# A change to a kernel

A Trainium2 kernel in raw Bass. Each change is traced through the code before it is run; then its result is given, and at the end why.

## The kernel

This version passes the check below. Parts that the changes do not touch are left out, as marked.

~~~python
from contextlib import ExitStack
import concourse.bass as bass
from concourse import mybir
P = 128
ALU = mybir.AluOpType
ACT = mybir.ActivationFunctionType
AX = mybir.AxisListType
F32 = mybir.dt.float32
BF16 = mybir.dt.bfloat16
I32 = mybir.dt.int32
I16 = mybir.dt.int16
BIG = 1.0e30
EPS = 1e-5
SLOPE = 0.2
HEADS = 8
BJ = 4
BE = P * BJ
SLOTS = 7
AHEAD = 4
BB = 14
SPLITS = 3
SPAN = 5
RAW = SLOTS
LATE = 4
def gnn_kernel(nc, x, src, dst, sage_w, sage_b, Wq, bq, Wk, bk, Wv, bv, Wo, bo, W1, b1, W2, b2,
               bn1_g, bn1_b, bn2_g, bn2_b, out):
    N, D = x.shape
    E = src.shape[0]
    DF = W1.shape[1]
    C = D // HEADS
    KD, KF = D // P, DF // P
    NT = -(-N // P)
    NP = NT * P
    NL = N - (NT - 1) * P
    NB = -(-E // BE)
    EP = NB * BE
    VS = D + HEADS
    RW = D + 2 * HEADS
    BATCH = BB * BE
    KS = NB // BB
    R = BB * HEADS
# ... lines 42 to 44 left out
    LOADS_BEHIND, STORES_BEHIND = 2, 3
    COLS = NB * BJ
    BT = 4
    BN = BT * P
    BATCHES = NT // BT
# ... lines 50 to 56 stand in the diff
    tables = [dram(f"h_table{i}", (NP, D)) for i in range(3)]
    early_tables = [None] + [dram(f"h_early{i}", (NP, D)) for i in range(1, 3)]
    x1_dram = dram("x1_dram", (P, NT, D))
    hln_dram = dram("hln_dram", (NT + LOADS_BEHIND, P, D))
    vs_table = dram("vs_table", (NP, VS))
    hc_dram = dram("hc_dram", (P, NT + STORES_BEHIND, KD * P))
# ... lines 63 to 70 stand in the diff
        def ps(name, shape):
            return ctx.enter_context(nc.psum_tensor(name, shape, F32))
        def sem(name):
            return ctx.enter_context(nc.semaphore(name))
        hN_words, ring_words = NT * D, SLOTS * BJ * VS
        o_se = 32256
        arena_words = 46252
        arena = sb("arena", [P, arena_words])
        h_nodes = arena[:, 0:hN_words].rearrange("p (t d) -> p t d", d=D)
        o_ring = hN_words
        ring = arena[:, o_ring:o_ring + ring_words].rearrange("p (s w) -> p s w", w=VS)
# ... lines 82 to 88 left out
        def place(words):
            of = arena[:, at_word[0]:at_word[0] + words]
# ... lines 91 to 160 left out
        NI = NB + SLOTS
# ... lines 162 to 166 left out
        HB = NB // 2
        o_raw = o_se + 6 * NI + 3 * BE
        raw_i = arena[0:HB, o_raw:o_raw + 4 * BE].bitcast(I32).rearrange("p (k h e) -> p k h e", k=2, h=2)
        raw_f = arena[0:HB, o_raw + 4 * BE:o_raw + 8 * BE].rearrange("p (k h e) -> p k h e", k=2, h=2)
        o_keep = o_raw + 8 * BE
        raw_ends = arena[0:HB, o_keep:o_keep + 8].bitcast(I32).rearrange("p (h c) -> p h c", h=2)
# ... lines 173 to 184 left out
        pads = arena[0:1, o_se + 4 * NI:o_se + 4 * NI + 3 * BE].bitcast(I32).rearrange("a (i e) -> a i e", e=BE)
# ... lines 186 to 191 left out
        bn6 = sb("bn6", [P, KD, NT + STORES_BEHIND, 6])
        raw6 = bn6[:, 1, 0:RAW * BJ, :]
        raw_words = bn6[:, 1, RAW * BJ:NT + STORES_BEHIND, :].rearrange("p t s -> p (t s)")
        raw_mv = raw_words[:, 0:2 * RAW * BJ].rearrange("p (m c) -> p m c", c=2)
        raw_scale, raw_shift = (raw_words[:, (2 + i) * RAW * BJ:(3 + i) * RAW * BJ] for i in range(2))
        bn2 = sb("bn2", [P, NT, 2])
        s_rest = bn6[:].rearrange("p f t s -> p (f t s)")[:, 0:NT * HEADS].rearrange("p (t h) -> p t h", h=HEADS)
        rstd = sb("rstd", [P, NT])
        shift = sb("shift", [P, NT])
# ... lines 201 to 204 left out
        col_of, at = {}, 0
        for name, v, k in (("bo", bo, KD), ("g1", bn1_g, KD), ("b1n", bn1_b, KD), ("g2", bn2_g, KD),
                           ("b2n", bn2_b, KD), ("b2", b2, KD), ("b1", b1, KF)):
            col_of[name] = (at, k, v)
            at += k
        def col(name, k):
# ... lines 211 to 217 stand in the diff
        marks_out = sem("marks_out")
        pads_made = sem("pads_made")
        passed = sem("passed")
        consts_made = sem("consts_made")
        ident_made = sem("ident_made")
# ... lines 223 to 239 left out
        def by_partition(table):
            return table.rearrange("(p t) d -> p t d", t=NT)
# ... lines 242 to 250 left out
        for i, (w, b) in enumerate(((Wq, bq), (Wk, bk), (Wv, bv))):
            setup_dmas.append((w_qkv[:, :, i * D:(i + 1) * D], w.rearrange("(k p) n -> p k n", p=P)))
            setup_dmas.append((b_qkv[:, i * D:(i + 1) * D], b.rearrange("(a d) -> a d", a=1).broadcast_to([P, D])))
        for name, (at, k, v) in col_of.items():
            for i in range(k):
# ... lines 256 to 287 stand in the diff
                act.dma_start(by_partition(early_tables[l])[:, NT - 1, :], zeros[:].bitcast(F32)).then_inc(const_in, 16)
            for to, of in late_dmas:
                act.dma_start(to, of).then_inc(const_in, 16)
        def setup_gpsimd(pool):
            pool.memset(pads[:, 0, :], NP).then_inc(pads_made, 1)
            pool.memset(pads[:, 1, :], -1).then_inc(pads_made, 1)
            pool.memset(pads[:, 2, :], 0).then_inc(pads_made, 1)
# ... lines 295 to 300 left out
            pool.memset(ring[:, :, D:D + 1], 1.0).then_inc(consts_made, 1)
            pool.memset(ones_c, 1.0).then_inc(consts_made, 1)
            pool.iota(starts_c, [[0, 1]], 0, P, allow_small_or_imprecise_dtypes=True).then_inc(consts_made, 1)
            pool.iota(blocks_c, [[1, NI]], -SLOTS, 0, allow_small_or_imprecise_dtypes=True).then_inc(consts_made, 1)
            pool.iota(batch_first[:], [[BB, KS + 1]], 0, 0, allow_small_or_imprecise_dtypes=True).then_inc(consts_made, 1)
        NCONST = 11
        def setup_vector(dve):
            dve.wait_ge(consts_made, NCONST)
# ... lines 309 to 315 stand in the diff
                ins.then_inc(walk_made, 1)
                dve.wait_ge(walk_made, step[0])
            link(dve.tensor_copy(raw_f, raw_i))
            link(dve.tensor_scalar(node_tile, raw_i[:, 1], 7, None, ALU.logical_shift_right))
            link(dve.tensor_scalar(raw_f[:, 1], raw_f[:, 1], float(NT), None, ALU.mult))
            link(dve.scalar_tensor_tensor(raw_f[:, 1], node_tile, float(1 - P * NT), raw_f[:, 1], ALU.mult, ALU.add))
            for k, to in ((0, dst_e[:]), (1, src_e[:, 0:COLS])):
                dve.wait_ge(walk_turned, k + 1)
                for h in range(2):
                    link(dve.tensor_copy(to[:, h * HB * BJ:(h + 1) * HB * BJ].rearrange("p (b j) -> p j b", j=BJ),
                                         banks[:, 2 * k + h, 0:HB * BJ].rearrange("p (j b) -> p j b", j=BJ)))
            assert step[0] == EDGES_TURNED
            dve.wait_ge(walk_turned, 3)
            link(dve.tensor_scalar(cmp_c[0:TC, 0:NB], banks[0:TC, 7, 0:NB], starts_c[0:TC], None, ALU.is_lt))
            link(dve.tensor_reduce(count_c[0:TC], cmp_c[0:TC, 0:NB], AX.X, ALU.add))
            link(dve.tensor_scalar(count_c[0:TC], count_c[0:TC], -1.0, 0.0, ALU.add, ALU.max))
            link(dve.tensor_scalar(cmp_c[0:NT], blocks_c[0:NT], count_c[0:NT], None, ALU.is_ge))
            dve.wait_ge(walk_turned, 5)
            link(dve.tensor_copy(row_f, banks[0:1, 6, 0:TC]))
            link(dve.scalar_tensor_tensor(tile_span[:], row_f[0:1, 1:TC], float(NB), row_f[0:1, 0:NT], ALU.mult, ALU.add))
            dve.wait_ge(walk_turned, 6)
            link(dve.tensor_tensor(need_f, banks[0:1, 5, 0:NI], blocks_c[0:1], ALU.add))
            link(dve.tensor_scalar(need_f, need_f, float(BJ), float(BJ), ALU.mult, ALU.add))
            assert step[0] == WALKED - 1
            dve.tensor_scalar(need[:], need_f, float(BJ), None, ALU.max).then_inc(walk_made, 1)
        EDGES_TURNED = 8
        WALKED = EDGES_TURNED + 9
        def batch_tables_vector(dve):
# ... lines 344 to 366 left out
            link(dve.tensor_tensor(left, one, joined, ALU.mult))
            link(dve.memset(left[:, 0:NB:BB], 0.0))
            link(dve.memset(right, 0.0))
            link(dve.tensor_tensor(right[:, 0:NB - 1], one[:, 0:NB - 1], joined[:, 1:NB], ALU.mult))
            link(dve.memset(right[:, BB - 1:NB:BB], 0.0))
            link(dve.tensor_scalar(run_marks[:], run_marks[:], -1.0, BIG, ALU.add, ALU.mult))
            link(dve.memset(batch_f[:, 0:2], 0.0))
            link(dve.tensor_scalar(batch_f[:, 2:KS + 2], banks[0:1, 5, SLOTS + BB - 1:NI:BB], -1.0, None, ALU.add))
# ... lines 375 to 377 left out
            def per_batch(a):
                return a.rearrange("a (k t) -> a k t", t=1).broadcast_to([1, KS + 1, NT])
            b_from, b_to = per_tile(row_f[0:1, 0:NT]), per_tile(row_f[0:1, 1:NT + 1])
            lo, hi = (unit_f[0:1, i] for i in range(2))
# ... lines 382 to 388 stand in the diff
            link(dve.tensor_tensor(keep_w[:, :, BE], raw_i[:, 0, :, BE - 1], raw_ends[:, :, 3], ALU.is_equal))
            link(dve.tensor_scalar(keep_w, keep_w, -1.0, BIG, ALU.add, ALU.mult))
            for h in range(2):
                link(dve.tensor_scalar(raw_16[:, h, :], raw_f[:, 0, h, :], raw_f[:, 0, h, 0:1], None, ALU.subtract))
            assert step[0] == TABLES
        TABLES = 34
        def batch_tables_scalar(act):
            act.wait_ge(tables_made, TABLES)
            for h in range(2):
                act.dma_start(keep_dram[h * HB * HEADS:(h + 1) * HB * HEADS, :].rearrange("(b q) e -> b q e", q=HEADS),
                              keep_w[:, h, :].rearrange("b (o e) -> b o e", o=1).broadcast_to([HB, HEADS, BE + 2])).then_inc(marks_out, 16)
                act.dma_start(dst16_dram[:, h * HB * BE:(h + 1) * HB * BE].rearrange("a (b e) -> (a b) e", e=BE),
                              raw_16[:, h, :]).then_inc(marks_out, 16)
        def walk_tables_tensor(pe):
# ... lines 403 to 405 left out
            for k in range(2):
                pe.wait_ge(walk_made, (1, 4)[k])
                for h in range(2):
                    for j in range(BJ):
                        last = pe.transpose(banks[:, 2 * k + h, j * HB:(j + 1) * HB], raw_f[:, k, h, j:BE:BJ], ident[0:HB, 0:HB])
                last.then_inc(walk_turned, 1)
            pe.wait_ge(walk_made, EDGES_TURNED)
            pe.matmul(banks[0:TC, 7, 0:NB], ones_row[0:1, 0:TC], dst_e[0:1, 0:COLS:BJ], start=True, stop=True).then_inc(walk_turned, 1)
            pe.matmul(banks[0:1, 4, 0:NB], ident[:, P - 1:P], dst_e[:, BJ - 1:COLS:BJ], start=True, stop=True).then_inc(walk_turned, 1)
            pe.wait_ge(walk_made, EDGES_TURNED + 3)
# ... lines 416 to 422 stand in the diff
        ln_var = sem("ln_var")
        ln_sqrt = sem("ln_sqrt")
        ln_fold = sem("ln_fold")
        ln_done = sem("ln_done")
        pad_zero = sem("pad_zero")
        stored0 = sem("stored0")
        x_tiles = x[0:(NT - 1) * P, :].rearrange("(t p) d -> p t d", p=P)
        def load_x(sp, g):
            t0, t1 = ln_groups[g]
            t1 = min(t1, NT - 1)
            sp.dma_start(h_nodes[:, t0:t1, :], x_tiles[:, t0:t1, :]).then_inc(ln_in[g], 16)
        def norm_x_sync(sp):
            for g in range(1, len(ln_groups)):
# ... lines 436 to 478 stand in the diff
                apart(pool)
                for j in range(BJ):
# ... lines 481 to 523 stand in the diff
        last_stored = [sem(f"last_stored{l}") for l in range(2)]
        LAST_STORES = 16 * (NT // GS + 2)
        LATE_STEPS = LATE + 2
        def late_ends_vector(dve):
            step = [0]
# ... lines 529 to 536 left out
            link(dve.tensor_scalar(late_ids, iota_n[:], float(NT), float(NT - 1), ALU.mult, ALU.add))
# ... lines 538 to 562 left out
        def late_rows_vector(dve, l):
            for b in range(LATE):
                dve.wait_ge(landed[b], since("landed", l, 16 * BJ))
                dve.wait_ge(late_found, l * LATE + b + 1)
                for i in range(2):
                    rows = ring[:, b * BJ + 2 * i:b * BJ + 2 * i + 2, 0:D]
# ... lines 569 to 574 left out
        W = {n: sem(n) for n in TOTAL if n != "landed"}
        landed = [sem(f"landed{s}") for s in range(SLOTS)]
# ... lines 577 to 586 left out
        def gathers(pool, w, width, may_fill):
            def rounds(i2):
                for half in range(2):
                    pool.wait_ge(idx_in[half], i2 * 16 + (w * HALF + 1) * 16)
                    for n in range(RAW if w == 0 and half == 0 and isinstance(i2, int) else 0, BB):
# ... lines 592 to 595 left out
                        for j in range(BJ):
                            pool.indirect_dma_start(ring[:, s * BJ + j, 0:width], None, table,
                                                    bass.IndirectOffsetOnAxis(idx_v[:, half, n * BJ + j:n * BJ + j + 1], 0)
                                                    ).then_inc(landed[s], 16)
# ... lines 600 to 602 left out
        def relay(sp, w):
            if w == 0:
                for half in range(2):
                    load_indices(sp, half, half)
                sp.sem_inc(W["slots_free"], SLOTS)
# ... lines 608 to 610 left out
            def ready(i, s):
                sp.wait_ge(landed[s], since("landed", w, (i + 1) * (16 * BJ)))
                if isinstance(i, int) and i == 0:
                    if w == 0:
                        sp.wait_ge(ln_done, NT + (s + 1) * BJ)
# ... lines 616 to 643 left out
        def base_and_span(dve, w, t):
            b0, b1 = span(dve, t)
            if w > 0 or not isinstance(t, int) or t > 0:
                dve.wait_ge(W["onehot_made"], since("onehot_made", w, (b0 + t) * BJ))
            dve.tensor_scalar(iota_t[:], iota_n[:], tile_base[:, bass.ds(t, 1)], None, ALU.add).then_inc(W["base_moved"], 1)
            return b0, b1
        def onehots(dve, w, t, b0, b1, behind_first=None):
            dve.wait_ge(W["base_moved"], since("base_moved", min(w, 3), t + 1))
            apart(dve)
            def of_block(b):
                for j in range(BJ):
                    dve.wait_ge(W["onehot_used"], since("onehot_used", w, (b + t) * BJ + j + 1))
                    dve.tensor_scalar(onehot[:, j, :], iota_t[:], dst_e[:, bass.ds(b * BJ + j, 1)], None,
                                      ALU.is_equal).then_inc(W["onehot_made"], 1)
            if behind_first is None:
                with dve.Fori(b0, b1 + 1) as b:
                    of_block(b)
            else:
                of_block(b0)
                behind_first()
                with dve.If(b0 < b1):
                    with dve.Fori(b0 + 1, b1 + 1) as b:
                        of_block(b)
        def sage_gpsimd(pool, l):
            if l == 0:
                raw_rows_gpsimd(pool)
                pool.wait_ge(stored0, 16 * len(ln_groups))
            else:
                pool.wait_ge(const_in, CONSTS)
# ... lines 673 to 675 left out
            def may_fill(i, s):
                if l > 0 and isinstance(i, int) and i == 0 and s == LATE:
                    pool.wait_ge(last_stored[l - 1], LAST_STORES)
                pool.wait_ge(W["slots_free"], since("slots_free", l, i * SLOTS + s + 1))
# ... lines 680 to 682 left out
        def sage_tensor(pe, l):
            if l == 0:
                walk_tables_tensor(pe)
                pe.wait_ge(walk_made, WALKED)
                pe.wait_ge(const_in, FIRST_CONSTS)
                pe.sem_inc(W["onehot_used"], BJ)
            else:
                pe.wait_ge(const_in, CONSTS)
                late_rows_tensor(pe, l)
            idle_ps = banks[:, 3 if l < 2 else 7, :]
            def sums(t):
                b0, b1 = span(pe, t)
# ... lines 695 to 745 left out
        def sage_vector(dve, l):
            def means(t):
# ... lines 748 to 750 left out
                dve.reciprocal(small[:, 1:2], small[:, 0:1]).then_inc(W["deg"], 1)
                dve.wait_ge(W["deg"], since("deg", l, 2 * t + 2))
                wait(dve, W["turned"], since("turned", l, t))
                dve.tensor_scalar(mean[:], agg[:, 0:D], small[:, 1:2], None, ALU.mult).then_inc(W["mean_made"], 1)
            def residual(t):
                dve.wait_ge(x_in, 16 * t + 16)
                dve.wait_ge(W["out_done"], since("out_done", l, t + 1))
                dve.tensor_tensor(h_nodes[:, t, :], dense[:, 0:D], x_tile[:], ALU.add).then_inc(W["h_made"], 1)
                dve.wait_ge(W["h_made"], since("h_made", l, t + 1))
                apart(dve)
                dve.bn_stats(stats6, h_nodes[:, t, :]).then_inc(x1_stats, 1)
                dve.wait_ge(x1_stats, 2 * t + 1)
                apart(dve)
                dve.bn_aggr(mean_var, stats6).then_inc(x1_stats, 1)
                dve.wait_ge(x1_stats, 2 * t + 2)
                dve.tensor_scalar(var_eps, mean_var[:, 1:2], EPS, None, ALU.add).then_inc(Q["var"], 1)
            def step(t):
                onehots(dve, l, t, *base_and_span(dve, l, t))
                means(t)
            def last_layer_step(t):
# ... lines 771 to 775 left out
                if there(t):
                    onehots(dve, l, t, *base_and_span(dve, l, t), behind_first=between)
                    means(t)
                else:
# ... lines 780 to 795 stand in the diff
                batch_tables_vector(dve)
                with dve.Fori(GS, 2 * GS) as t:
                    step(t)
                late_ends_vector(dve)
# ... lines 800 to 807 left out
        def sage_scalar(act, l):
            to = by_partition(tables[l + 1]) if l < 2 else x1_dram
            early = by_partition(early_tables[l + 1]) if l < 2 else None
            def own_rows(t):
                wait(act, W["turned"], since("turned", l, t))
                act.activation(h_self[:], h_nodes[:, t, :], ACT.Copy).then_inc(W["self_made"], 1)
# ... lines 814 to 817 left out
            def store(t, n=1):
                act.wait_ge(W["h_made"], since("h_made", l, t + n))
                if l == 2:
                    act.dma_start(to[:, bass.ds(t, n), :], h_nodes[:, bass.ds(t, n), :]).then_inc(W["stored"], 16)
                    return
                if not isinstance(t, int) or t < NT - 1:
                    act.dma_start(early[:, bass.ds(t, n), :], h_nodes[:, bass.ds(t, n), :]).then_inc(W["stored"], 16)
                act.dma_start(to[:, bass.ds(t, n), :], h_nodes[:, bass.ds(t, n), :]).then_inc(last_stored[l], 16)
            def step(t):
# ... lines 827 to 830 left out
                act.activation(h_nodes[:, t, :], dense[:, 0:D], ACT.Relu).then_inc(W["h_made"], 1)
# ... lines 832 to 837 left out
            def root_of(t):
                act.wait_ge(Q["var"], t + 1)
                act.activation(root, var_eps, ACT.Sqrt).then_inc(Q["sqrt"], 1)
# ... lines 841 to 875 left out
        Q = {n: sem(f"q_{n}") for n in ("var", "sqrt", "fold", "h_made", "turned", "lhs_made", "out_done",
                                        "taken", "step", "s_made", "hln_out", "vs_out")}
        stats6, mean_var, var_eps, root, scale1, shift1 = (
            small[:, a:b] for a, b in ((40, 46), (46, 48), (48, 49), (49, 50), (50, 51), (51, 52)))
        def norm_fold_vector(dve, t):
# ... lines 881 to 883 left out
            dve.reciprocal(scale1, root).then_inc(Q["fold"], 1)
            dve.wait_ge(Q["fold"], 2 * t + 1)
            dve.scalar_tensor_tensor(shift1, mean_var[:, 0:1], -1.0, scale1, ALU.mult, ALU.mult).then_inc(Q["fold"], 1)
            dve.wait_ge(Q["fold"], 2 * t + 2)
            apart(dve)
        def norm_scalar(act, t):
            wait(act, Q["turned"], t)
            wait(act, Q["hln_out"], 16 * t)
            act.wait_ge(Q["fold"], 2 * t + 2)
            apart(act)
            act.activation(hln, h_nodes[:, t, :], ACT.Relu, bias=shift1, scale=scale1).then_inc(Q["h_made"], 1)
# ... lines 895 to 915 left out
        def values_out_scalar(act, t):
            act.wait_ge(Q["taken"], t + 1)
            act.wait_ge(Q["s_made"], t + 1)
            act.dma_start(by_partition(vs_table)[:, bass.ds(t, 1), :], vs_tile.rearrange("p (o d) -> p o d", o=1)).then_inc(Q["vs_out"], 16)
        def project_vector(dve, t):
# ... lines 921 to 925 left out
            dve.tensor_tensor(qk[:, 0:D], qk[:, 0:D], qk[:, D:2 * D], ALU.mult).then_inc(Q["step"], 1)
# ... lines 927 to 930 left out
            dve.tensor_scalar(s_node[:, t, :], small[:, 8:8 + HEADS], float(C) ** -0.5, None, ALU.mult).then_inc(Q["step"], 1)
# ... lines 932 to 982 left out
        def attend_gpsimd(pool):
# ... lines 984 to 986 left out
            with pool.Fori(0, KS // 2) as k2:
                for half in range(2):
                    pool.wait_ge(cols_for[half], k2 * 16 + 16)
                    for s in range(BB):
                        pool.wait_ge(G["slot_free"], k2 * (2 * BB) + (half * BB + s + 1))
                        apart(pool)
                        for j in range(BJ):
                            at = (half * BB + s) * BJ + j
                            pool.indirect_dma_start(v_ring[:, at, 0:VS], None, vs_table,
                                                    bass.IndirectOffsetOnAxis(idx_v[:, half, s * BJ + j:s * BJ + j + 1], 0)
                                                    ).then_inc(landed_v[half * 2 + s // SLOTS], 16)
# ... lines 998 to 1048 left out
        def attend_tensor(pe):
# ... lines 1050 to 1053 left out
            def scores(k, c, half):
                s0, s1 = CHUNKS[c]
                for s in range(s0, s1):
                    for g in range(BJ):
                        at = (s - s0) * BE + g * P
# ... lines 1059 to 1153 left out
            def weigh(k):
                t0, t1 = tiles_of_batch(pe, k)
# ... lines 1156 to 1164 left out
                _, b1 = unit(pe, k, t0)
# ... lines 1166 to 1172 left out
                with pe.If(t1 > t0):
                    with pe.Fori(t0 + 1, t1 + 1) as t:
                        b0, b1 = unit(pe, k, t)
# ... lines 1176 to 1196 left out
        def attend_scalar(act):
# ... lines 1198 to 1214 left out
            def scores_in(k):
                for half in range(2):
                    act.wait_ge(landed_v[k % 2 * 2 + half], ROUND_DMAS * (k // 2 + 1))
                    blocks = slice(half * SLOTS, (half + 1) * SLOTS)
# ... lines 1219 to 1221 left out
            def softmax(k):
# ... lines 1223 to 1241 left out
                to = batch_slots(k).rearrange("p (s j) w -> p j s w", j=BJ)
# ... lines 1243 to 1268 left out
            def weigh(k):
                t0, t1 = tiles_of_batch(act, k)
# ... lines 1271 to 1302 left out
        def attend_vector(dve):
# ... lines 1304 to 1429 left out
            def attention(t, k):
# ... lines 1431 to 1447 left out
                dve.tensor_tensor(heads(mean[:]), heads(x_tile[:]), spread(den), ALU.mult).then_inc(G["attn_made"], 1)
            def out_stats(t, rows):
                dve.wait_ge(G["h_made"], (t + 1) * KD)
                apart(dve)
                for f in range(KD):
                    dve.bn_stats(bn6[:, f, bass.ds(t, 1), :].rearrange("p t s -> p (t s)"), rows[f]).then_inc(G["h_stats"], 1)
            def weighted(b, slot, s):
                v = v_ring[:, bass.ds(slot * BJ, BJ), 0:D].rearrange("p j (h c) -> p j h c", h=HEADS)
                w = back_w[:, :, bass.ds(s * HEADS, HEADS)].rearrange("p j (h o) -> p j h o", o=1)
                dve.tensor_tensor(v, v, w.broadcast_to([P, BJ, HEADS, C]), ALU.mult).then_inc(G["rows_ready"], 1)
# ... lines 1458 to 1462 left out
            def weigh(k, t0, t1):
# ... lines 1464 to 1467 left out
                def pairs(t, b0, b1):
# ... lines 1469 to 1472 left out
                _, b1 = unit(dve, k, t0)
                pairs(t0, k * BB, b1)
                with dve.If(t1 > t0):
                    with dve.Fori(t0 + 1, t1 + 1) as t:
                        b0, b1 = unit(dve, k, t)
# ... lines 1478 to 1489 left out
        F = {n: sem(f"f_{n}") for n in ("step", "var", "root", "hb_made", "f1_done", "f1_taken", "z_done", "z_made",
                                        "stats2", "x1_in", "zs_made", "turned", "o_made", "o_out")}
        var, scale, bias = (small[:, 40 + 2 * i:42 + 2 * i] for i in range(3))
        FOLD_STEPS = KD + 4
        def fold_norm(dve, w, gname, bname):
            n = w * FOLD_STEPS
            first, count = ((STORES_BEHIND, NT), (0, BATCHES + 1))[w]
            mv = small[:, 32:36].rearrange("p (f c) -> p f c", f=KD)
            g, b = (cols[:, col_of[name][0]:col_of[name][0] + KD] for name in (gname, bname))
            for f in range(KD):
                dve.bn_aggr(mv[:, f, :], bn6[:, f, first:first + count, :].rearrange("p t s -> p (t s)")).then_inc(F["step"], 1)
            n += KD
            dve.wait_ge(F["step"], n)
            dve.tensor_scalar(var, mv[:, :, 1], EPS, None, ALU.add).then_inc(F["var"], 1)
            dve.wait_ge(F["root"], w + 1)
# ... lines 1505 to 1511 left out
        def roots(act, w):
            act.wait_ge(F["var"], w + 1)
            act.activation(var, var, ACT.Sqrt).then_inc(F["root"], 1)
# ... lines 1515 to 1522 left out
        def feed_forward_vector(dve):
# ... lines 1524 to 1527 left out
            def norm(i):
                for f in range(KD):
                    dve.tensor_scalar(batch(i, f), batch(i, f), scale[:, f:f + 1], bias[:, f:f + 1], ALU.mult, ALU.add).then_inc(F["hb_made"], 1)
# ... lines 1531 to 1533 left out
            def residual(i):
# ... lines 1535 to 1542 left out
                for f in range(KD):
                    rows = h_cols[:, NT - 1, f, 0:NL] if isinstance(i, int) and i == BATCHES else batch(i, f)
                    dve.bn_stats(bn6[:, f, slot, :].rearrange("p t s -> p (t s)"), rows).then_inc(F["stats2"], 1)
# ... lines 1546 to 1553 left out
            for g, (t0, t1) in enumerate(out_groups):
                dve.wait_ge(F["turned"], g + 1)
                x1_g = x1_late[:, t0:t1, :].rearrange("p t d -> p (t d)")
                dve.tensor_tensor(x1_g, x1_g, turned_bank(g)[:, 0:(t1 - t0) * D], ALU.add).then_inc(F["o_made"], 1)
# ... lines 1558 to 1560 left out
        def feed_forward_tensor(pe):
# ... lines 1562 to 1592 left out
            for g, (t0, t1) in enumerate(out_groups):
# ... lines 1594 to 1598 left out
                for t in range(t0, t1):
                    for f in range(KD):
                        at = (t - t0) * D + f * P
                        last = pe.transpose(turned_bank(g)[:, at:at + P], h_cols[:, t, f, :], ident[:])
                last.then_inc(F["turned"], 1)
        def feed_forward_scalar(act):
            roots(act, 0)
            def take(i, half):
                for m in range(KF):
# ... lines 1608 to 1610 left out
                    act.activation(f1[:, half, m, 0:nodes_of(i)], banks[:, m, 0:nodes_of(i)], ACT.Relu,
                                   bias=col("b1", m)).then_inc(F["f1_taken"], 1)
# ... lines 1613 to 1619 left out
            for t0, t1 in out_groups:
                for f in range(KD):
                    of = h_cols[:, t0:t1, f, :]
                    act.activation(of, of, ACT.Identity, bias=bias[:, f:f + 1], scale=scale[:, f:f + 1]).then_inc(F["zs_made"], 1)
        def feed_forward_sync(sp):
            sp.wait_ge(G["dst_made"], KS)
            for to, of in ((w_1, W1), (w_2, W2)):
                sp.dma_start(to, of.rearrange("(k p) n -> p k n", p=P)).then_inc(late_in, 16)
            sp.wait_ge(G["a_used"], pairs_of(sp, NB - BB - 1 + SLOTS))
# ... lines 1629 to 1639 left out
            for g, (t0, t1) in enumerate(out_groups):
                sp.wait_ge(F["o_made"], g + 1)
                t1 = min(t1, NT - 1)
                sp.dma_start(out_t[:, t0:t1, :], x1_late[:, t0:t1, :]).then_inc(F["o_out"], 16)
# ... lines 1644 to 1646 left out
        def _(sp):
            setup_sync(sp)
            sp.wait_ge(walk_made, WALKED)
            for l in range(3):
                sage_sync(sp, l)
            attend_sync(sp)
# ... lines 1653 to 1661 stand in the diff
                sage_scalar(act, l)
            attend_scalar(act)
            feed_forward_scalar(act)
        @block.vector
# ... lines 1666 to 1672 stand in the diff
            feed_forward_vector(dve)
        @block.tensor
        def _(pe):
            for l in range(3):
                sage_tensor(pe, l)
# ... lines 1678 to 1680 left out
        def _(pool):
# ... lines 1682 to 1685 left out
_INS = ["x", "src", "dst"] + [f"L0_gnn_{n}" for i in range(3) for n in (f"W{i}_self", f"W{i}_neigh", f"b{i}")] + [
# ... lines 1687 to 1706 left out
~~~

## The check

Each version is built for the chip and then run in the instruction-level simulator with its race detector on. The run must end, and the outputs must be finite and agree with the reference within bounds. A version can fail by a data race, a semaphore race, a deadlock, NaN or inf, wrong values, a read of memory that it has not written, or a refusal by the build. The simulator fills memory that was never written with NaN and refuses most reads of bytes that still belong to an earlier tile.

## Change 1, to the kernel above

~~~diff
--- before.py
+++ after.py
@@ -50,7 +50,7 @@
     GO = 7
     GS = 8
     ROUNDS = NB // SLOTS
-    assert NB % SLOTS == 0 and NB % (2 * BB) == 0 and KD == 2 and R <= P and BB == 2 * SLOTS
+    assert E % BE and E // BE == NB - 1 and NB % SLOTS == 0 and NB % (2 * BB) == 0 and KD == 2 and R <= P and BB == 2 * SLOTS
     assert NT % GS == 1 and NT % GO == 0 and BATCHES % 2 == 0 and NT - BATCHES * BT == 1
     def dram(name, shape, dt=F32):
         return nc.dram_tensor(name, shape, dt, kind="Internal").ap()
@@ -63,8 +63,6 @@
     s_dram = dram("s_dram", (2 * NP + P, DW), BF16)
     keep_dram = dram("keep_dram", (NB * HEADS, BE + 2), BF16)
     dst16_dram = dram("dst16_dram", (1, EP), I16)
-    dst_ext = dram("dst_ext", (1, EP + BE), I32)
-    src_ext = dram("src_ext", (1, EP), I32)
     with ExitStack() as ctx:
         def sb(name, shape, dt=F32):
             return ctx.enter_context(nc.sbuf_tensor(name, shape, dt))
@@ -211,7 +209,6 @@
             return cols[:, col_of[name][0] + k:col_of[name][0] + k + 1]
         const_in = sem("const_in")
         raw_in = sem("raw_in")
-        ext_in = sem("ext_in")
         edges_in = sem("edges_in")
         ends_in = sem("ends_in")
         tables_made = sem("tables_made")
@@ -256,32 +253,32 @@
                 setup_dmas.append((cols[:, at + i:at + i + 1], v[i * P:(i + 1) * P].rearrange("(p a) -> p a", a=1)))
         first_dmas, late_dmas = setup_dmas[0:3], setup_dmas[3:]
         FIRST_CONSTS, CONSTS = 16 * len(first_dmas), 16 * (len(setup_dmas) + 2)
+        EDGE_DMAS, END_DMAS = 8, 8
         def setup_sync(sp):
             sp.dma_start(raw_idx[:].rearrange("p (b j) -> p b j", j=BJ),
                          src[0:RAW * BE].rearrange("(b p j) -> p b j", p=P, j=BJ)).then_inc(raw_in, 16)
             load_x(sp, 0)
-            sp.dma_start(dst_ext[0:1, 1:1 + E].rearrange("a (r c) -> (a r) c", r=32),
-                         dst.rearrange("(r c) -> r c", r=32)).then_inc(ext_in, 16)
-            sp.dma_start(src_ext[0:1, 0:E].rearrange("a (r c) -> (a r) c", r=32),
-                         src.rearrange("(r c) -> r c", r=32)).then_inc(ext_in, 16)
             sp.wait_ge(pads_made, 3)
-            sp.dma_start(dst_ext[0:1, 0:1], pads[:, 1, 0:1]).then_inc(ext_in, 16)
-            sp.dma_start(dst_ext[0:1, 1 + EP:BE + EP], pads[:, 1, 0:BE - 1]).then_inc(ext_in, 16)
-            sp.dma_start(dst_ext[0:1, 1 + E:1 + EP], pads[:, 0, 0:EP - E]).then_inc(ext_in, 16)
-            sp.dma_start(src_ext[0:1, E:EP], pads[:, 2, 0:EP - E]).then_inc(ext_in, 16)
+            whole, rest = E // BE, E % BE
+            for k, of in ((0, dst), (1, src)):
+                rows = of[0:whole * BE].rearrange("(b e) -> b e", e=BE)
+                sp.dma_start(raw_i[:, k, 0, :], rows[0:HB]).then_inc(edges_in, 16)
+                sp.dma_start(raw_i[0:HB - 1, k, 1, :], rows[HB:NB - 1]).then_inc(edges_in, 16)
+                sp.dma_start(raw_i[HB - 1:HB, k, 1, 0:rest], of[whole * BE:E].rearrange("(a e) -> a e", a=1)).then_inc(edges_in, 16)
+                sp.dma_start(raw_i[HB - 1:HB, k, 1, rest:BE], pads[:, 2 * k, rest:BE]).then_inc(edges_in, 16)
             norm_x_sync(sp)
-            sp.wait_ge(ext_in, 16 * 6)
-            for k, of in ((0, dst_ext[0:1, 1:1 + EP]), (1, src_ext[0:1, :])):
-                for h in range(2):
-                    sp.dma_start(raw_i[:, k, h, :],
-                                 of[:, h * HB * BE:(h + 1) * HB * BE].rearrange("a (b e) -> (a b) e", e=BE)).then_inc(edges_in, 16)
-            for c, of in ((0, dst_ext[0:1, 0:EP]), (1, dst_ext[0:1, BE:BE + EP])):
-                for h in range(2):
-                    blocks = of[:, h * HB * BE:(h + 1) * HB * BE].rearrange("a (b e) -> (a b) e", e=BE)
-                    sp.dma_start(raw_ends[:, h, 2 * c:2 * c + 2], blocks[:, 0:2]).then_inc(ends_in, 16)
-        def setup_scalar(act):
             for to, of in first_dmas:
-                act.dma_start(to, of).then_inc(const_in, 16)
+                sp.dma_start(to, of).then_inc(const_in, 16)
+            pairs = dst[BE - 1:BE - 1 + (NB - 2) * BE].rearrange("(b e) -> b e", e=BE)[:, 0:2]
+            last_pair = dst[(NB - 1) * BE - 1:(NB - 1) * BE + 1].rearrange("(a e) -> a e", a=1)
+            sp.dma_start(raw_ends[0:1, 0, 0:1], pads[:, 1, 0:1]).then_inc(ends_in, 16)
+            sp.dma_start(raw_ends[1:HB, 0, 0:2], pairs[0:HB - 1]).then_inc(ends_in, 16)
+            sp.dma_start(raw_ends[0:HB - 1, 1, 0:2], pairs[HB - 1:NB - 2]).then_inc(ends_in, 16)
+            sp.dma_start(raw_ends[HB - 1:HB, 1, 0:2], last_pair).then_inc(ends_in, 16)
+            sp.dma_start(raw_ends[:, 0, 2:4], pairs[0:HB]).then_inc(ends_in, 16)
+            sp.dma_start(raw_ends[0:HB - 2, 1, 2:4], pairs[HB:NB - 2]).then_inc(ends_in, 16)
+            sp.dma_start(raw_ends[HB - 2:HB - 1, 1, 2:4], last_pair).then_inc(ends_in, 16)
+            sp.dma_start(raw_ends[HB - 1:HB, 1, 3:4], pads[:, 1, 0:1]).then_inc(ends_in, 16)
         def late_setup_scalar(act):
             act.wait_ge(consts_made, NCONST)
             for l in range(1, 3):
@@ -309,7 +306,7 @@
             dve.tensor_scalar(ident[:], iota_n[:], part[:, 0:1], None, ALU.is_equal).then_inc(ident_made, 1)
         def walk_tables_vector(dve):
             TC = NT + 1
-            dve.wait_ge(edges_in, 64)
+            dve.wait_ge(edges_in, 16 * EDGE_DMAS)
             step = [0]
             def link(ins):
                 step[0] += 1
@@ -382,7 +379,7 @@
             link(dve.tensor_tensor(lo, b_from, per_batch(batch_first[:]), ALU.max))
             link(dve.scalar_tensor_tensor(hi, per_batch(batch_first[:]), float(BB - 1), b_to, ALU.add, ALU.min))
             link(dve.scalar_tensor_tensor(unit_table[:].rearrange("a (k t) -> a k t", t=NT), hi, 256.0, lo, ALU.mult, ALU.add))
-            dve.wait_ge(ends_in, 64)
+            dve.wait_ge(ends_in, 16 * END_DMAS)
             link(dve.memset(keep_w, 0.0))
             link(dve.tensor_tensor(keep_w[:, :, 0], raw_i[:, 0, :, 0], raw_ends[:, :, 0], ALU.is_equal))
             link(dve.tensor_tensor(keep_w[:, :, 1:BE], raw_i[:, 0, :, 1:BE], raw_i[:, 0, :, 0:BE - 1], ALU.is_equal))
@@ -416,7 +413,7 @@
             pe.matmul(banks[0:1, 6, 0:TC], count_c[0:TC], ident[0:TC, 0:TC], start=True, stop=True).then_inc(walk_turned, 1)
             pe.wait_ge(walk_made, EDGES_TURNED + 4)
             pe.matmul(banks[0:1, 5, 0:NI], ones_c[0:NT], cmp_c[0:NT], start=True, stop=True).then_inc(walk_turned, 1)
-        ln_groups = [(0, 4), (4, 13), (13, 25), (25, 37), (37, NT)]
+        ln_groups = [(0, 4), (4, 13), (13, 25), (25, 37), (37, 45), (45, NT)]
         ln_in = [sem(f"ln_in{g}") for g in range(len(ln_groups))]
         ln_stats = sem("ln_stats")
         ln_aggr = sem("ln_aggr")
@@ -436,43 +433,101 @@
                 load_x(sp, g)
             sp.wait_ge(pad_zero, 1)
             sp.dma_start(h_nodes[0:NL, NT - 1, :], x[(NT - 1) * P:N, :]).then_inc(ln_in[-1], 16)
+        raw_groups = [(0, 1)] + [(b, min(b + 2, RAW)) for b in range(1, RAW, 2)]
+        norm_order = [("x", 0), ("x", 1), ("x", 2), ("x", 3), ("r", 0), ("r", 1), ("x", 4), ("x", 5), ("r", 2), ("r", 3)]
+        assert len(norm_order) == len(ln_groups) + len(raw_groups)
+        def norm_group(kind, g):
+            if kind == "x":
+                t0, t1 = ln_groups[g]
+                return (t1 - t0, [h_nodes[:, t, :] for t in range(t0, t1)], bn6[:, 0, t0:t1, :], bn2[:, t0:t1, :],
+                        rstd[:, t0:t1], shift[:, t0:t1])
+            m0, m1 = (b * BJ for b in raw_groups[g])
+            return m1 - m0, [ring[:, m, 0:D] for m in range(m0, m1)], raw6[:, m0:m1, :], raw_mv[:, m0:m1, :], raw_scale[:, m0:m1], raw_shift[:, m0:m1]
+        def norm_place(kind, g):
+            at = norm_order.index((kind, g))
+            return at, sum(norm_group(*of)[0] for of in norm_order[0:at + 1])
+        def norm_stats_vector(dve, kind, g):
+            n, rows, six, mv, scale, _ = norm_group(kind, g)
+            _, upto = norm_place(kind, g)
+            if kind == "x":
+                dve.wait_ge(ln_in[g], 32 if ln_groups[g][1] == NT else 16)
+            for i in range(n):
+                if kind == "r" and i % BJ == 0:
+                    dve.wait_ge(landed[raw_groups[g][0] + i // BJ], 16 * BJ)
+                dve.bn_stats(six[:, i, :], rows[i]).then_inc(ln_stats, 1)
+            dve.wait_ge(ln_stats, upto)
+            for i in range(n):
+                dve.bn_aggr(mv[:, i, :], six[:, i, :]).then_inc(ln_aggr, 1)
+            dve.wait_ge(ln_aggr, upto)
+            dve.tensor_scalar(scale, mv[:, :, 1], EPS, None, ALU.add).then_inc(ln_var, 1)
+        def norm_fold_rows_vector(dve, kind, g):
+            _, _, _, mv, scale, moved = norm_group(kind, g)
+            at, _ = norm_place(kind, g)
+            dve.wait_ge(ln_sqrt, at + 1)
+            dve.reciprocal(scale, scale).then_inc(ln_fold, 1)
+            dve.wait_ge(ln_fold, 2 * at + 1)
+            dve.scalar_tensor_tensor(moved, mv[:, :, 0], -1.0, scale, ALU.mult, ALU.mult).then_inc(ln_fold, 1)
         def norm_x_vector(dve):
             dve.memset(h_nodes[:, NT - 1, :], 0.0).then_inc(pad_zero, 1)
-            def fold(g):
-                t0, t1 = ln_groups[g]
-                dve.wait_ge(ln_sqrt, g + 1)
-                dve.reciprocal(rstd[:, t0:t1], rstd[:, t0:t1]).then_inc(ln_fold, 1)
-                dve.wait_ge(ln_fold, 2 * g + 1)
-                dve.scalar_tensor_tensor(shift[:, t0:t1], bn2[:, t0:t1, 0], -1.0, rstd[:, t0:t1],
-                                         ALU.mult, ALU.mult).then_inc(ln_fold, 1)
-            for g, (t0, t1) in enumerate(ln_groups):
-                dve.wait_ge(ln_in[g], 32 if t1 == NT else 16)
-                for t in range(t0, t1):
-                    dve.bn_stats(bn6[:, 0, t, :], h_nodes[:, t, :]).then_inc(ln_stats, 1)
-                dve.wait_ge(ln_stats, t1)
-                for t in range(t0, t1):
-                    dve.bn_aggr(bn2[:, t, :], bn6[:, 0, t, :]).then_inc(ln_aggr, 1)
-                dve.wait_ge(ln_aggr, t1)
-                dve.tensor_scalar(rstd[:, t0:t1], bn2[:, t0:t1, 1], EPS, None, ALU.add).then_inc(ln_var, 1)
-                if g:
-                    fold(g - 1)
-            fold(len(ln_groups) - 1)
-        def norm_x_scalar(act):
-            rows = by_partition(tables[0])
-            for g in range(len(ln_groups) + 1):
-                if g < len(ln_groups):
+            norm_stats_vector(dve, "x", 0)
+            norm_fold_rows_vector(dve, "x", 0)
+            walk_tables_vector(dve)
+            norm_stats_vector(dve, "x", 1)
+            norm_stats_vector(dve, "x", 2)
+            norm_fold_rows_vector(dve, "x", 1)
+            norm_stats_vector(dve, "x", 3)
+            norm_fold_rows_vector(dve, "x", 2)
+            norm_stats_vector(dve, "r", 0)
+            norm_fold_rows_vector(dve, "x", 3)
+            norm_stats_vector(dve, "r", 1)
+            norm_fold_rows_vector(dve, "r", 0)
+            norm_stats_vector(dve, "x", 4)
+            norm_fold_rows_vector(dve, "r", 1)
+            norm_stats_vector(dve, "x", 5)
+            norm_fold_rows_vector(dve, "x", 4)
+            norm_fold_rows_vector(dve, "x", 5)
+        def norm_ring_vector(dve):
+            norm_stats_vector(dve, "r", 2)
+            norm_stats_vector(dve, "r", 3)
+            norm_fold_rows_vector(dve, "r", 2)
+            norm_fold_rows_vector(dve, "r", 3)
+        def norm_rows_scalar(act):
+            rows_out = by_partition(tables[0])
+            def root(kind, g):
+                at, _ = norm_place(kind, g)
+                scale = norm_group(kind, g)[4]
+                act.wait_ge(ln_var, at + 1)
+                act.activation(scale, scale, ACT.Sqrt).then_inc(ln_sqrt, 1)
+            def norm(kind, g):
+                n, rows, _, _, scale, moved = norm_group(kind, g)
+                at, _ = norm_place(kind, g)
+                act.wait_ge(ln_fold, 2 * at + 2)
+                for i in range(n):
+                    act.activation(rows[i], rows[i], ACT.Relu, bias=moved[:, i:i + 1], scale=scale[:, i:i + 1]).then_inc(ln_done, 1)
+                if kind == "x":
                     t0, t1 = ln_groups[g]
-                    act.wait_ge(ln_var, g + 1)
-                    act.activation(rstd[:, t0:t1], rstd[:, t0:t1], ACT.Sqrt).then_inc(ln_sqrt, 1)
-                if g:
-                    t0, t1 = ln_groups[g - 1]
-                    act.wait_ge(ln_fold, 2 * g)
-                    for t in range(t0, t1):
-                        act.activation(h_nodes[:, t, :], h_nodes[:, t, :], ACT.Relu, bias=shift[:, t:t + 1],
-                                       scale=rstd[:, t:t + 1]).then_inc(ln_done, 1)
                     act.wait_ge(ln_done, t1)
-                    act.dma_start(rows[:, t0:t1, :], h_nodes[:, t0:t1, :]).then_inc(stored0, 16)
-        raw_groups = [(0, 1)] + [(b, min(b + 2, RAW)) for b in range(1, RAW, 2)]
+                    act.dma_start(rows_out[:, t0:t1, :], h_nodes[:, t0:t1, :]).then_inc(stored0, 16)
+            root("x", 0)
+            norm("x", 0)
+            root("x", 1)
+            root("x", 2)
+            norm("x", 1)
+            root("x", 3)
+            norm("x", 2)
+            root("r", 0)
+            norm("x", 3)
+            root("r", 1)
+            root("x", 4)
+            root("x", 5)
+            norm("x", 4)
+            norm("x", 5)
+            norm("r", 0)
+            norm("r", 1)
+            root("r", 2)
+            root("r", 3)
+            norm("r", 2)
+            norm("r", 3)
         def raw_rows_gpsimd(pool):
             pool.wait_ge(raw_in, 16)
             for s in range(RAW):
@@ -481,43 +536,6 @@
                     pool.indirect_dma_start(ring[:, s * BJ + j, 0:D], None, x,
                                             bass.IndirectOffsetOnAxis(raw_idx[:, s * BJ + j:s * BJ + j + 1], 0)
                                             ).then_inc(landed[s], 16)
-        def raw_stats_vector(dve, g):
-            b0, b1 = raw_groups[g]
-            m0, m1 = b0 * BJ, b1 * BJ
-            for b in range(b0, b1):
-                dve.wait_ge(landed[b], 16 * BJ)
-                for m in range(b * BJ, b * BJ + BJ):
-                    dve.bn_stats(raw6[:, m, :], ring[:, m, 0:D]).then_inc(ln_stats, 1)
-            dve.wait_ge(ln_stats, NT + m1)
-            for m in range(m0, m1):
-                dve.bn_aggr(raw_mv[:, m, :], raw6[:, m, :]).then_inc(ln_aggr, 1)
-            dve.wait_ge(ln_aggr, NT + m1)
-            dve.tensor_scalar(raw_scale[:, m0:m1], raw_mv[:, m0:m1, 1], EPS, None, ALU.add).then_inc(ln_var, 1)
-        def raw_fold_vector(dve, g):
-            m0, m1 = (b * BJ for b in raw_groups[g])
-            dve.wait_ge(ln_sqrt, len(ln_groups) + g + 1)
-            dve.reciprocal(raw_scale[:, m0:m1], raw_scale[:, m0:m1]).then_inc(ln_fold, 1)
-            dve.wait_ge(ln_fold, 2 * (len(ln_groups) + g) + 1)
-            dve.scalar_tensor_tensor(raw_shift[:, m0:m1], raw_mv[:, m0:m1, 0], -1.0, raw_scale[:, m0:m1],
-                                     ALU.mult, ALU.mult).then_inc(ln_fold, 1)
-        def raw_rows_scalar(act):
-            def root(g):
-                m0, m1 = (b * BJ for b in raw_groups[g])
-                act.wait_ge(ln_var, len(ln_groups) + g + 1)
-                act.activation(raw_scale[:, m0:m1], raw_scale[:, m0:m1], ACT.Sqrt).then_inc(ln_sqrt, 1)
-            def norm(g):
-                m0, m1 = (b * BJ for b in raw_groups[g])
-                act.wait_ge(ln_fold, 2 * (len(ln_groups) + g) + 2)
-                for m in range(m0, m1):
-                    act.activation(ring[:, m, 0:D], ring[:, m, 0:D], ACT.Relu, bias=raw_shift[:, m:m + 1],
-                                   scale=raw_scale[:, m:m + 1]).then_inc(ln_done, 1)
-            root(0)
-            norm(0)
-            for g in range(1, len(raw_groups)):
-                root(g)
-                if g > 1:
-                    norm(g - 1)
-            norm(len(raw_groups) - 1)
         late_ends_made = sem("late_ends_made")
         late_found = sem("late_found")
         late_added = sem("late_added")
@@ -780,16 +798,8 @@
                     between()
                 if there(t - 5):
                     project_vector(dve, t - 5)
-            def raw_rows():
-                for g in range(1, len(raw_groups)):
-                    raw_stats_vector(dve, g)
-                    if g > 1:
-                        raw_fold_vector(dve, g - 1)
-                raw_fold_vector(dve, len(raw_groups) - 1)
             if l == 0:
-                raw_stats_vector(dve, 0)
-                raw_fold_vector(dve, 0)
-                onehots(dve, 0, 0, *base_and_span(dve, 0, 0), behind_first=raw_rows)
+                onehots(dve, 0, 0, *base_and_span(dve, 0, 0), behind_first=lambda: norm_ring_vector(dve))
                 means(0)
                 with dve.Fori(1, GS) as t:
                     step(t)
@@ -1653,9 +1663,7 @@
             feed_forward_sync(sp)
         @block.scalar
         def _(act):
-            norm_x_scalar(act)
-            setup_scalar(act)
-            raw_rows_scalar(act)
+            norm_rows_scalar(act)
             sage_scalar(act, 0)
             batch_tables_scalar(act)
             for l in range(1, 3):
@@ -1666,7 +1674,6 @@
         def _(dve):
             setup_vector(dve)
             norm_x_vector(dve)
-            walk_tables_vector(dve)
             for l in range(3):
                 sage_vector(dve, l)
             attend_vector(dve)
~~~

### Trace

1. Inventory, in diff order.
- Assert: adds `E % BE and E // BE == NB - 1`.
- DRAM: `dst_ext` and `src_ext` go; so does semaphore `ext_in`.
- `setup_sync`: edges go straight into `raw_i` (8 DMAs on `edges_in`) and block ends into `raw_ends` (8 DMAs on `ends_in`). `first_dmas` moves to SP.
- `setup_scalar` goes.
- Waits: `edges_in` and `ends_in` now wait for 128.
- `ln_groups`: 6 groups instead of 5.
- Norm code: one `norm_order` over x and ring groups, touching `ln_stats`, `ln_aggr`, `ln_var`, `ln_sqrt`, `ln_fold`, `ln_done`, `bn6`, `bn2`, `rstd`, `shift`, `raw_*` and `stored0`.
- Raw helpers removed; `walk_tables_vector` now sits inside `norm_x_vector`. The scalar and vector blocks follow suit.

2. Sizes. KD = 2 gives D = 256 and VS = 264. The groups end above 45, and the asserts need NT % 8 == 1, NT % 7 == 0 and NT % 4 == 1, so NT = 49 fits. E is not printed. NB = ceil(E/512), so the new assert fails only when E is a multiple of 512. In that case the passing code would have issued `pads[:, 0, 0:EP - E]` with zero elements. The assert should therefore hold.

3. Edge loads. For k = 0, `rows` holds NB-1 blocks. `rows[0:HB]` fills half 0. `rows[HB:NB - 1]` is HB-1 rows into `raw_i[0:HB - 1, k, 1, :]`. Partition HB-1 gets `rest` real edges and then `pads[:, 0, rest:BE]` = NP. For k = 1, `pads[:, 2, ...]` = 0. These values match the old `pads[:, 0]` and `pads[:, 2]` tails. Every word is written once, by four DMAs to disjoint bytes per k. DVE waits 16*8 = 128, the full total, so all of it has landed. `sp.wait_ge(pads_made, 3)` covers the memsets.

4. Ends. Pair i is (dst[(i+1)*512-1], dst[(i+1)*512]) for i = 0..NB-3, and `last_pair` is pair NB-2. The slice ends at (NB-1)*BE-1, which is inside E.
- Columns 0:2 need pair b-1 for block b. Half 0, partitions 1..HB-1, takes pairs 0..HB-2. Half 1, partitions 0..HB-2, takes HB-1..NB-3. Partition HB-1 takes pair NB-2. Block 0 takes -1.
- Columns 2:4 need pair b. Half 0 takes 0..HB-1. Half 1, partitions 0..HB-3, takes HB..NB-3. Partition HB-2 takes the last pair, and partition HB-1 column 3 takes -1.

Left unwritten are `raw_ends[0, 0, 1]` and `raw_ends[HB-1, 1, 2]`. Are they read? The users are `raw_ends[:, :, 0]` and `raw_ends[:, :, 3]` only, and both are fully written. There are eight DMAs, so 128 is the total.

5. Lifetime of `pads`. Formerly all pad reads finished before `edges_in` DMAs were issued (`ext_in` 96). Now two `ends_in` DMAs read `pads[:, 1, 0:1]`, word o_se + 4*NI + 512, and DVE waits for them only at `ends_in` 128 in the batch tables. Any DVE table placed over that word and written earlier, with nothing else ordering the two, would race. Candidates are `unit_f`, `cmp_c` and `row_f`, whose placement lies in left-out lines 162-166 and 173-184. Printed bounds: pads ends at o_se + 4*NI + 3*BE, and raw begins 2*NI later. Six NI rows from o_se would end at 6*NI; with NB = 112, NI = 119, that is 714, below 476+512 = 988. A `unit_f` starting there would cover it. The printed lines do not decide this; it stays an open risk.

6. `first_dmas` on SP. They are issued after `norm_x_sync`, which needs `pad_zero`, incremented by the first DVE instruction of `norm_x_vector`; its own prerequisite is `consts_made`. PE waits `FIRST_CONSTS` = 48 on the same `const_in` that ACT later raises in `late_setup_scalar`. Can late increments fill 48? The Trainium skill (DMA page) says same-queue DMAs have no completion FIFO, so the move removes no completion order that existed. The call site of `late_setup_scalar` is left out.

7. Group counts. Sizes in order: x0 4, x1 9, x2 12, x3 12, r0 4, r1 8, x4 8, x5 4, r2 8, r3 8. Running: 4, 13, 25, 37, 41, 49, 57, 61, 69, 77. DVE statistics run x0, x1, x2, x3, r0, r1, x4, x5, r2, r3, exactly `norm_order`, so `ln_stats` and `ln_aggr` waits equal everything issued. Folds run in the same order, so `2 * at + 1` holds for each. ACT roots run in the same order too, so `ln_sqrt` at + 1 means the right group.

8. `ln_done`. ACT norms run x0..x5, then r0..r3. Waits before stores are 4, 13, 25, 37, 45, 49, and each is the exact count because r0 comes after x5. The relay waits `NT + (s + 1) * BJ`: slot 0 gives 53, after r0; slot 6 gives 77, after r3. Had r0 been normalised in its statistics place, the store waits 45 and 49 would be too low; it is not. `stored0` gets 6*16 and its wait uses `len(ln_groups)`.

9. Crossing waits, DVE against ACT.
- F(x0) needs root x0: ACT does it first.
- F(x1) follows S(x1), S(x2); ACT has N(x0), R(x1), R(x2), and no root needs F(x1).
- N(x1) needs F(x1). R(x3) needs S(x3), after F(x1).
- N(x2) needs F(x2). R(r0) needs S(r0), after F(x2).
- F(x3) needs R(x3), done. N(x3) needs F(x3). R(r1) needs S(r1).
- F(r0) needs R(r0), before N(x3). F(r1) needs R(r1), after N(x3).
- R(x4), R(x5) need S(x4), S(x5). F(x4), F(x5) follow their roots.
- R(r2) needs S(r2), inside `behind_first`. That comes after the onehots of block 0, which need `onehot_used` up to 4, supplied by PE's `sem_inc(BJ)` after `walk_made` and `const_in` 48. Neither needs r2.

No cycle appears.

10. Gathers and walk. S(r0) waits `landed[0]` 64. Pool issues the raw gathers after `raw_in`, before it waits for `stored0`, so no circle forms. The walk tables need PE transposes and matmuls, `ident`, `consts_made` and `edges_in`. SP's later `walk_made` wait comes after all setup DMAs.

11. Hazards in data. `raw6` is `bn6[:, 1, 0:28]` and `raw_words` is rows 28..51, 144 words against 112 used. x statistics use `bn6[:, 0]`, so they are disjoint. ACT writes ring and node rows only after `ln_fold` 2*at+2, which follows the statistics that read them. ACT's root waits `ln_var`, and DVE's reciprocal waits `ln_sqrt`. The scalar operands `scale` and `moved` are both covered by 2*at+2. This observes the Vector page's warning that an engine's own order does not make read-after-write safe.

12. Last group. (45, 49): `load_x` brings tiles 45..47, and `norm_x_sync` brings the partial tile 48 after `pad_zero`. The total is 32 and the wait is 32. The semaphore count is unchanged, one `ln_in` more and `ext_in` less. Group 4 waits 16.

13. Weighing. Counts, orders and the rebuilt ends all close. The riskiest new access is the late DMA read of `pads[:, 1, 0:1]`, bounded by `dve.wait_ge(ends_in, 16 * END_DMAS)`; only a table written over it before that wait would give a race, and no printed line shows one. The forecast is a pass, with a data race as the main alternative.

Verdict before the run: it passes the check (chance of passing: 68 in 100).

### Result

The version failed with a data race.

~~~text
RaceCondition: Single-core race (core 0)
WRITE(arena) without proper synchronization with prior op READ(arena) that updates stored0 to 16, but this WRITE only waited on stored0 >= 0. The prior op is SDMA packets on HWDGE queue of Activation (qActDynamicHW) engines 0,1,2,3,4,5,6,7,8,9,10,11,12,13,14,15 (#0 on engine 0).
Prior Instruction I-12864 : ACT DMACopy wait:S[ln_done]>=4 out=[dt.float32@h_table0_set:[[12544, 128], [1, 1024]]] in=[dt.float32@arena_set:[[46252, 128], [1, 1024]]] queue=qActDynamicHW mode=Copy oob_is_err=True cce_op=AluOpType.bypass single_packet=False ant_dge_precooked=True  update:S[stored0]+=16
Current Instruction I-12980 : ACT Activation out=[dt.float32@arena_set:[[46252, 128], [1, 256]]] in=[dt.float32@banks_set+1024:[[4096, 128], [1, 256]], 0, 1, 0] func=ActivationFunctionType.Relu  update:S[h_made]++1
~~~

## Trying a fix

The prior operation is the first `stored0` store, which waits `ln_done` >= 4 and reads `h_nodes[:, 0:4, :]`. The current one is an ACT Relu that raises `h_made` and overwrites a 256-word node row. ACT never waits on `stored0`; Pool does, but only after the raw gathers, which likely already feed tile 0. Formerly `first_dmas` followed all stores on ACT's queue, so their writes came after the stores' reads on each ring. PE waited `const_in` 48, and the Relu waits on PE's result. Moving them to SP broke this chain; step 6 considered only completion order. A repair can tie every store read to PE's wait. Issuing `first_dmas` on ACT after `norm("x", 5)` does so for all six groups and also keeps all `const_in` DMAs on one queue.

~~~diff
--- before.py
+++ after.py
@@ -268,6 +268,4 @@
                 sp.dma_start(raw_i[HB - 1:HB, k, 1, rest:BE], pads[:, 2 * k, rest:BE]).then_inc(edges_in, 16)
             norm_x_sync(sp)
-            for to, of in first_dmas:
-                sp.dma_start(to, of).then_inc(const_in, 16)
             pairs = dst[BE - 1:BE - 1 + (NB - 2) * BE].rearrange("(b e) -> b e", e=BE)[:, 0:2]
             last_pair = dst[(NB - 1) * BE - 1:(NB - 1) * BE + 1].rearrange("(a e) -> a e", a=1)
@@ -523,4 +521,6 @@
             norm("x", 4)
             norm("x", 5)
+            for to, of in first_dmas:
+                act.dma_start(to, of).then_inc(const_in, 16)
             norm("r", 0)
             norm("r", 1)
~~~

The three constant loads again follow every table store on ACT's rings, so PE's wait for 48 covers the stores' reads before any layer 0 Relu. The count stays 48. ACT issues them before `root("r", 2)`, and reaching that point needs nothing behind PE's `const_in` wait, so no deadlock appears. The remaining risk is a hidden second race, chiefly the `ends_in` reads of `pads[:, 1, 0:1]` against batch tables whose placement is left out. A pass is likelier than not. Chance of passing: 77 in 100.

The patched version passed the check.

The pass bears out that the lost order between the stores' reads and PE's wait was the fault, and it shows no second one; the patched version was not run on a chip. The patch cures the race, provided the constant loads reach every ring that the stores use. Which three loads these are, and the wait that ties the Relu to PE's result, stand in left-out lines, so that part of the chain is inferred and only the pass supports it. It gives up the move of `first_dmas` to SP and keeps the rest of the change. A wait of ACT for `stored0` 96 before `sage_scalar` would be more direct and would allow the move to SP.

## Why change 1 failed

The rule comes from the Trainium skill's DMA page: on one queue of one engine, a later descriptor's completion means that earlier descriptors have finished reading. Before the change, PE's wait for `FIRST_CONSTS` therefore guarded the stored node rows as well as the constants.

On a chip nothing printed orders the pair in the failing version either, so `h_table0` could receive overwritten rows; whether timing ever allows it is not run.

The trace in hindsight. Step 6 went wrong. It looked at exactly the moved DMAs and concluded "same-queue DMAs have no completion FIFO, so the move removes no completion order that existed". The order that mattered was that of earlier reads, not of completions. Step 8 checked the count of `stored0` but not who waits for it. Step 11 checked the norm writes against the statistics but not the later Relu into `h_nodes` against the store.

Step 5 left the late read of `pads` as an open risk, which the printed lines do not settle. The patched version has the same late read and passed the simulator, which reported nothing there. Step 13 was wrong to say that "Counts, orders and the rebuilt ends all close": the order between the stores' reads and the layer 0 Relu was open. It called the read of `pads` the riskiest new access, while the race was on `h_nodes`, which that weighing did not name.

To carry over. When DMAs and their semaphore move to another queue, list the earlier DMAs they stood behind and the buffers those read. A wait on the moved semaphore may have been the only thing that kept a later write off those bytes.
